# Three-layer gated graph network followed by residual graph attention

A Trainium2 kernel in Tile, and a series of changes to it. Each change is traced through the code, then its result is given.

The kernel takes 128 graphs in 32 groups of four and runs three recurrent graph layers and one attention layer with a residual on each group. Neighbour sums are matmuls over a 0/1 adjacency with float32 data split into three bf16 pieces, and the gate products use a seven-product block scheme accumulated in six named PSUM banks, with two more banks shared as `misc`. Transposes go through TensorE or through `dma_start_transpose` on 16-bit planes, while ScalarE, VectorE and GpSimd do the gates, norms and block sums. `Plan` records each operation with the buffers it reads and writes, and `Plan.run` lists the operations so that each follows its dependencies and each slot passes on only after all users of its previous buffer. The operations are then issued in that order under `tc.manual_schedule()`, and semaphores are derived from the accesses to the fixed tiles.

## The inputs

The reference program's inputs, by name, type and shape:

~~~text
x: float32 [128, 128, 256]
adj: int32 [128, 128, 128]
L0_gnn_weight: float32 [3, 256, 256]
L0_gnn_w_ih: float32 [768, 256]
L0_gnn_w_hh: float32 [768, 256]
L0_gnn_b_ih: float32 [768]
L0_gnn_b_hh: float32 [768]
L1_gnn_W: float32 [256, 256]
~~~

## The kernel

This version passes the check below.

~~~python
from contextlib import ExitStack
import concourse.bass as bass
import concourse.tile as tile
from concourse import mybir
from concourse.masks import make_identity
from concourse._compat import with_exitstack
F32 = mybir.dt.float32
BF16 = mybir.dt.bfloat16
I32 = mybir.dt.int32
U16 = mybir.dt.uint16
AF = mybir.ActivationFunctionType
OP = mybir.AluOpType
AX = mybir.AxisListType
P = 128
G = 4
EPS = 1e-5
ALPHA = 0.2
SETS = 4
EARLY = 3
SLOT = 18150
MARGIN = 5000
GATES = 18150
BIG = 3.0e38
class Buf:
    def __init__(self, tag, key, prev):
        self.tag, self.key, self.prev = tag, key, prev
        self.slot, self.accesses, self.left, self.users = None, [], 0, []
class Plan:
    LAG = {"PE": 250, "ACT": 300, "DVE": 300, "POOL": 300, "SP": 4000}
    def __init__(self, tags):
        self.tags = tags
        self.nodes, self.last, self.group, self.due, self.chain = [], {}, 0, 0, []
        self.marks, self.turns, self.waiting, self.phase = {}, [], {}, 0
    def buf(self, tag):
        n, kind = self.tags[tag]
        if kind == "free" or kind == "turn":
            b = Buf(tag, tag, None)
            if kind == "turn":
                self.waiting.setdefault(tag, []).append((self.phase, len(self.waiting.get(tag, ())), b))
            return b
        key = (tag, self.group % SETS if kind == "set" else 0)
        uses = self.last.setdefault(key, [])
        b = Buf(tag, key, uses[-n] if len(uses) >= n else None)
        b.slot = (key[1], len(uses) % n)
        uses.append(b)
        return b
    def op(self, eng, ns, fn, reads=(), writes=(), room=(), due=None, mark=None,
           turn=None, two=False, lag=None):
        i, deps = len(self.nodes), set()
        for b in room:
            if b.prev is not None:
                deps.update(a[0] for a in b.prev.accesses)
        for is_write, group in ((False, reads), (True, writes)):
            for item in group:
                b, lo, hi = item if isinstance(item, tuple) else (item, 0, 1 << 30)
                for j, w, l, h in b.accesses:
                    if (w or is_write) and l < hi and lo < h:
                        deps.add(j)
                if is_write and b.prev is not None:
                    deps.update(a[0] for a in b.prev.accesses)
        for is_write, group in ((False, reads), (True, writes)):
            for item in group:
                b, lo, hi = item if isinstance(item, tuple) else (item, 0, 1 << 30)
                b.accesses.append((i, is_write, lo, hi))
        deps.discard(i)
        bufs = {id(x[0] if isinstance(x, tuple) else x): (x[0] if isinstance(x, tuple) else x)
                for x in list(reads) + list(writes) + list(room)}
        free = [b for b in bufs.values() if self.tags[b.tag][1] in ("free", "turn")]
        for b in free:
            b.users.append(i)
            b.left += 1
        self.nodes.append([eng, ns, fn, deps, free, self.due if due is None else due,
                           two or eng == "POOL", self.LAG[eng] if lag is None else lag])
        if due is not None:
            self.chain.append(i)
        if mark is not None:
            self.marks[mark] = i
        if turn is not None:
            self.turns.append((i, turn))
    def run(self):
        nodes = self.nodes
        users = [[] for _ in nodes]
        for i, n in enumerate(nodes):
            for j in n[3]:
                users[j].append(i)
        chain = sorted(self.chain, key=lambda i: nodes[i][5], reverse=True)
        bound = set(chain)
        waiting = {t: [b for _, _, b in sorted(w, key=lambda x: x[:2], reverse=True)]
                   for t, w in self.waiting.items()}
        after = [list(u) for u in users]
        for tag, w in waiting.items():
            n = self.tags[tag][0]
            for b, nxt in zip(w[n:], w):
                for i in b.users:
                    after[i].append(nxt.users[0])
        left = [0] * len(nodes)
        for u in after:
            for j in u:
                left[j] += 1
        topo = [i for i, n in enumerate(left) if not n]
        for i in topo:
            for j in after[i]:
                left[j] -= 1
                if not left[j]:
                    topo.append(j)
        assert len(topo) == len(nodes)
        rank = [0] * len(nodes)
        def rank_all():
            for i in reversed(topo):
                eng, ns, due = nodes[i][0], nodes[i][1], nodes[i][5]
                gap = 0 if i in bound else MARGIN
                rank[i] = min([due] + [rank[u] - (0 if nodes[u][0] == eng != "SP" else nodes[i][7])
                                       - (gap if u in bound else 0) for u in after[i]]) - ns
        rank_all()
        missing = [len(n[3]) for n in nodes]
        behind = [(i, self.marks[mark]) for i, mark in self.turns if mark in self.marks]
        for i, j in behind:
            nodes[i][5] = rank[j] + nodes[i][1]
            users[j].append(i)
            missing[i] += 1
        rank_all()
        for i, _ in behind:
            rank[i] = -float("inf")
        ready = {e: [] for e in self.LAG}
        at = [0.0] * len(nodes)
        for i, n in enumerate(nodes):
            if not missing[i]:
                ready[n[0]].append(i)
        clock, port = dict.fromkeys(self.LAG, 0.0), 0.0
        slots = {t: [0.0] * n for t, (n, kind) in self.tags.items()
                 if kind in ("free", "turn")}
        order, end = [], 0.0
        while len(order) < len(nodes):
            best = None
            for e, pool in ready.items():
                if not pool:
                    continue
                starts = []
                for i in pool:
                    if i in bound and i != chain[-1]:
                        continue
                    t = max(clock[e], at[i], port if nodes[i][6] else 0.0)
                    for b in nodes[i][4]:
                        if b.slot is None:
                            t = max(t, min(slots[b.tag]))
                            if b.tag in waiting and waiting[b.tag][-1] is not b:
                                t = float("inf")
                    starts.append((t, i))
                first = min((t for t, _ in starts), default=float("inf"))
                if first == float("inf"):
                    continue
                i = min((i for t, i in starts if t <= first), key=lambda i: (rank[i], i))
                if best is None or first < best[0]:
                    best = (first, e, i)
            t, e, i = best
            ready[e].remove(i)
            if i in bound:
                chain.pop()
            n = nodes[i]
            clock[e] = t + n[1]
            if n[6]:
                port = clock[e]
            end = max(end, clock[e])
            for b in n[4]:
                if b.slot is None:
                    if b.tag in waiting:
                        waiting[b.tag].pop()
                    b.slot = (0, min(range(len(slots[b.tag])), key=lambda k: slots[b.tag][k]))
                    slots[b.tag][b.slot[1]] = float("inf")
                b.left -= 1
                b.done = max(getattr(b, "done", 0.0), clock[e] + n[7])
                if not b.left:
                    slots[b.tag][b.slot[1]] = b.done
            for u in users[i]:
                missing[u] -= 1
                at[u] = max(at[u], clock[e] + (0 if nodes[u][0] == e != "SP" else n[7]))
                if not missing[u]:
                    ready[nodes[u][0]].append(u)
            order.append(i)
        self.end, self.clock = end, clock
        return order
@with_exitstack
def kernel_body(
    ctx: ExitStack,
    tc: tile.TileContext,
    x: bass.AP,
    adj: bass.AP,
    weight: bass.AP,
    w_ih: bass.AP,
    w_hh: bass.AP,
    b_ih: bass.AP,
    b_hh: bass.AP,
    w_att: bass.AP,
    out: bass.AP,
):
    nc = tc.nc
    B, N, D = x.shape
    L = weight.shape[0]
    KD = D // P
    NG = B // G
    GN = G * N
    H = GN // 2
    assert N == P and D == 2 * P and B % G == 0
    const = ctx.enter_context(tc.tile_pool(name="const", bufs=1))
    work = ctx.enter_context(tc.tile_pool(name="work", bufs=1))
    banks = ctx.enter_context(tc.tile_pool(name="banks", bufs=1, space=bass.MemoryType.PSUM))
    BUFS = {
        "at": (1, "all", work, [P, G, N]), "a": (6, "all", work, [P, G, N]),
        "hT": (1, "set", work, [P, KD, GN]), "rows": (2, "turn", work, [P, G, D]),
        "pl": (1, "turn", work, [P, 2, 3, GN]), "plT": (2, "turn", work, [P, 2, 3, GN]),
        "r1": (1, "turn", work, [P, G, D]), "p3": (1, "turn", work, [P, G, D]),
        "hs": (2, "turn", work, [P, 4, H]), "aT": (2, "turn", work, [P, KD, GN]),
        "gs": (2, "turn", work, [P, 4, H]),
        "st": (8, "all", work, [P, G, 6]), "mv": (8, "all", work, [P, G, 2]),
        "rs": (8, "all", work, [P, G]), "nm": (8, "all", work, [P, G]),
        "s": (2, "all", work, [P, G]), "top": (2, "all", work, [P, G]),
        "low": (2, "all", work, [P, G]),
        "den": (2, "all", work, [P, G]), "rden": (2, "all", work, [P, G]),
        "x_rz": (1, "turn", banks, [P, 2, H]), "x_n": (1, "turn", banks, [P, 2, H]),
        "y_rz": (1, "turn", banks, [P, 2, H]), "y_n": (1, "turn", banks, [P, 2, H]),
        "q_rz": (1, "turn", banks, [P, 2, H]), "q_n": (1, "turn", banks, [P, 2, H]),
        "misc": (2, "free", banks, [P, 2, H]),
        "t2_rz": (1, "free", work, [P, 2, H]), "t2_n": (1, "free", work, [P, 2, H]),
        "t3_rz": (1, "free", work, [P, 2, H]), "t3_n": (1, "free", work, [P, 2, H]),
        "rz": (2, "free", work, [P, 2, G * D]),
        "u": (2, "free", work, [P, G * D]), "d": (3, "free", work, [P, GN]),
        "x1": (2, "all", work, [P, G, D]), "h1": (1, "all", work, [P, G, D]),
        "hw": (1, "all", work, [P, D]), "e": (2, "all", work, [P, G, N]),
        "eT": (1, "all", work, [P, G, N]), "uT": (2, "all", work, [P, KD, GN]),
        "s_hh": (1, "all", const, [P, 7, 3, P]), "s_x0": (1, "all", const, [P, 7, 3, P]),
        "s_x1": (1, "all", const, [P, 7, 3, P]), "s_x2": (1, "all", const, [P, 7, 3, P]),
        "bias_i": (1, "all", const, [P, 3 * KD]), "bias_h": (1, "all", const, [P, 3 * KD]),
        "bias_s": (1, "all", const, [P, 3 * KD]),
        "seed_x": (1, "all", const, [P, 4, P]), "seed_q": (1, "all", const, [P, 4, P]),
        "w1": (1, "all", const, [P, KD, D]), "w1_out": (1, "all", const, [P, KD]),
        "w1_sum": (1, "all", const, [P, D]),
    }
    DTYPE = {"at": I32, "a": BF16, "pl": U16, "plT": U16, "p3": BF16}
    phys = {}
    def make(tag, n, kind, pool, shape):
        for s in range(SETS if kind == "set" else 1):
            for k in range(n):
                phys[tag, s, k] = pool.tile(shape, DTYPE.get(tag, F32), name=f"{tag}_{s}{k}")
    for tag, spec in BUFS.items():
        make(tag, *spec)
    def ap(b):
        return phys[(b.tag,) + b.slot]
    plan = Plan({t: v[:2] for t, v in BUFS.items()})
    op, buf = plan.op, plan.buf
    ident = const.tile([P, P], F32, name="ident")
    make_identity(nc, ident)
    eps = const.tile([P, G], F32, name="eps")
    nc.vector.memset(eps, EPS)
    neghalf = const.tile([P, G], F32, name="neghalf")
    nc.vector.memset(neghalf, -0.5)
    for kind in ("y_rz", "y_n"):
        y = phys[kind, 0, 0].rearrange("p q n -> p (q n)")
        for c in range(GN // P):
            nc.tensor.matmul(y[:, c * P:(c + 1) * P], ident, ident, start=(c == 0), stop=True,
                             skip_group_check=True)
    W = {t: buf(t) for t in ("s_hh", "s_x0", "s_x1", "s_x2", "bias_i", "bias_h", "bias_s", "seed_x",
                             "seed_q", "w1", "w1_out", "w1_sum")}
    spare = ["misc", "x_rz", "misc", "x_n", "misc", "q_rz", "misc", "q_n"]
    def bank(early=True):
        spare.append(spare.pop(0))
        return buf(spare[-1] if early else "misc")
    def last(tag):
        plan.group = SETS - 1
        return buf(tag)
    def load(dst, get, src, ns=100):
        op("SP", ns, lambda: nc.sync.dma_start(get(dst), src), [], [dst])
    def plain(b):
        t = ap(b)
        return t if len(t.shape) == 2 else t.rearrange("p a b -> p (a b)")
    def nat(b):
        return plain(b)[:, :3 * KD * D].rearrange("p (c e) -> p c e", e=D)
    def turned(src, dst, evict):
        for k in range(KD):
            for a in range(2):
                ps = bank()
                def turn(k=k, a=a, ps=ps):
                    for c in range(3):
                        nc.tensor.transpose(flat(ps)[:, c * P:(c + 1) * P],
                                            nat(src)[:, 3 * a + c, k * P:(k + 1) * P], ident)
                op("PE", 330, turn, [src], [ps])
                to_sbuf(evict[(2 * k + a) % len(evict)], 3 * P, ps, dst[k], 3 * P * a)
    def to_sbuf(eng, cols, ps, dst, at):
        copy = nc.scalar.copy if eng == "ACT" else nc.vector.tensor_copy
        op(eng, 150 + cols, lambda: copy(plain(dst)[:, at:at + cols], flat(ps)[:, :cols]),
           [ps], [(dst, at, at + cols)])
    def block_sums(src, dst, eng, ns):
        tt = (nc.gpsimd if eng == "POOL" else nc.vector).tensor_tensor
        def block(j, k):
            return plain(src[k])[:, :3 * D].rearrange("p (g j m) -> p g j m", g=3, j=2)[:, :, j, :]
        for i, j, k in ((0, 0, 0), (1, 0, 1), (3, 1, 1)):
            op("ACT", 520, lambda i=i, j=j, k=k: nc.scalar.copy(ap(dst)[:, i], block(j, k)),
               [src[k]], [(dst, i, i + 1)])
        op(eng, ns, lambda: tt(ap(dst)[:, 4], block(1, 0), block(1, 1), OP.add),
           src, [(dst, 4, 5)])
        op(eng, ns, lambda: tt(ap(dst)[:, 5], ap(dst)[:, 4], block(0, 0), OP.subtract),
           [src[0], (dst, 4, 5)], [(dst, 5, 6)])
        op(eng, ns, lambda: tt(ap(dst)[:, 6], block(0, 0), block(1, 0), OP.subtract),
           [src[0]], [(dst, 6, 7)])
        op(eng, ns, lambda: tt(ap(dst)[:, 2], block(0, 1), ap(dst)[:, 5], OP.subtract),
           [src[1], (dst, 5, 6)], [(dst, 2, 3)])
    def weights():
        plan.due, plan.phase = 10 ** 9, -1
        w_hh_nat, w_ih_nat = buf("rz"), buf("rz")
        w_msg = [buf("e") for _ in range(L)]
        def square(b):
            return plain(b).rearrange("p (k e) -> p k e", k=KD)
        def load_msg(layer):
            op("SP", 1300, lambda: nc.sync.dma_start(
                square(w_msg[layer]), weight[layer].rearrange("(k p) e -> p k e", p=P)),
               [], [w_msg[layer]])
        plan.due = -10 ** 6
        load(w_ih_nat, nat, w_ih.rearrange("(c p) e -> p c e", p=P), 4000)
        load_msg(0)
        plan.due = 10 ** 9
        load(w_hh_nat, nat, w_hh.rearrange("(c p) e -> p c e", p=P), 4000)
        load_msg(1)
        for t, src in (("bias_i", b_ih), ("bias_h", b_hh)):
            load(W[t], ap, src.rearrange("(c p) -> p c", p=P), 500)
        op("DVE", 170, lambda: nc.vector.tensor_add(ap(W["bias_s"]), ap(W["bias_i"]),
                                                    ap(W["bias_h"])),
           [W["bias_i"], W["bias_h"]], [W["bias_s"]])
        w_hhT, w_ihT = [buf("u"), buf("u")], [buf("x1"), buf("x1")]
        turned(w_ih_nat, w_ihT, ("DVE", "ACT"))
        uT = [buf("uT"), buf("uT")]
        homes = [[buf("h1"), last("hT")] for _ in range(L)]
        for layer in range(L):
            if layer == 1:
                turned(w_hh_nat, w_hhT, ("DVE", "ACT"))
                block_sums(w_hhT, W["s_hh"], "POOL", 1000)
            wT, half, msg = uT[layer // 2], layer % 2, w_msg[layer]
            for e in range(KD):
                ps = bank(layer == 0)
                def turn(ps=ps, e=e, msg=msg):
                    for k in range(KD):
                        nc.tensor.transpose(flat(ps)[:, k * P:(k + 1) * P],
                                            square(msg)[:, k, e * P:(e + 1) * P], ident)
                op("PE", 220, turn, [msg], [ps])
                to_sbuf("ACT", D, ps, wT, half * GN + e * D)
            if layer == 0:
                load_msg(2)
            w_x = homes[layer]
            for k in range(KD):
                for g0, gn in ((0, 512), (512, 3 * D - 512)):
                    ps = bank(layer == 0)
                    def compose(k=k, g0=g0, gn=gn, ps=ps, wT=wT, half=half):
                        for e in range(KD):
                            nc.tensor.matmul(
                                flat(ps)[:, :gn],
                                ap(wT)[:, half, e * D + k * P:e * D + (k + 1) * P],
                                plain(w_ihT[e])[:, g0:g0 + gn], start=(e == 0), stop=(e == KD - 1))
                    op("PE", 4 * gn * 27 // 32, compose,
                       [(wT, half * GN, (half + 1) * GN)] + w_ihT, [ps])
                    to_sbuf("DVE", gn, ps, w_x[k], g0)
            block_sums(w_x, W[f"s_x{layer}"], *(("POOL", 1000) if layer else ("DVE", 560)))
        tmp = [buf("e"), buf("e"), buf("eT")]
        for t, i, b in ((tmp[0], 0, b_ih), (tmp[1], 0, b_hh), (tmp[2], 0, b_hh), (tmp[2], 1, b_ih)):
            n = t is tmp[2]
            op("SP", 500, lambda t=t, i=i, b=b, n=n: nc.sync.dma_start(
                plain(t)[:, i * D:(i + (1 if n else 2)) * D],
                (b[2 * D:] if n else b[:2 * D]).rearrange("(o c) -> o c", o=1)
                .to_broadcast([P, D if n else 2 * D])), [], [(t, i, i + 1)])
        def halves(t, j):
            return plain(t).rearrange("p (q j m) -> p q j m", q=2, j=2)[:, :, j, :]
        def seeds():
            nc.gpsimd.tensor_tensor(plain(tmp[0]), plain(tmp[0]), plain(tmp[1]), OP.add)
            for t, q in ((tmp[0], 0), (tmp[2], 2)):
                nc.gpsimd.tensor_copy(ap(W["seed_x"])[:, q:q + 2, :], halves(t, 0))
                nc.gpsimd.tensor_tensor(ap(W["seed_q"])[:, q:q + 2, :], halves(t, 1), halves(t, 0),
                                        OP.subtract)
        op("POOL", 4000, seeds, tmp, [W["seed_x"], W["seed_q"]] + tmp[:1])
        load(W["w1"], ap, w_att.rearrange("(k p) e -> p k e", p=P), 1300)
        op("DVE", 690, lambda: nc.vector.tensor_reduce(ap(W["w1_out"]), ap(W["w1"]), AX.X, OP.add),
           [W["w1"]], [W["w1_out"]])
        ps = bank(False)
        def turn():
            for k in range(KD):
                nc.tensor.transpose(flat(ps)[:, k * P:(k + 1) * P],
                                    ap(W["w1_out"])[:, k:k + 1].to_broadcast([P, P]), ident)
        op("PE", 220, turn, [W["w1_out"]], [ps])
        to_sbuf("ACT", D, ps, W["w1_sum"], 0)
    def normed(src, dst, lo=0, hi=G):
        st, mv, rs, nm = buf("st"), buf("mv"), buf("rs"), buf("nm")
        part = slice(lo, hi)
        for b in range(lo, hi):
            op("DVE", 415, lambda b=b: nc.vector.bn_stats(ap(st)[:, b, :], ap(src)[:, b, :]),
               [(src, b, b + 1)], [(st, b, b + 1)])
        def aggr():
            for b in range(lo, hi):
                nc.vector.bn_aggr(ap(mv)[:, b, :], ap(st)[:, b, :])
        op("DVE", 160 * (hi - lo), aggr, [st], [mv])
        def rstd():
            nc.gpsimd.tensor_tensor(ap(rs)[:, part], ap(mv)[:, part, 1], eps[:, part], OP.add)
            nc.gpsimd.tensor_tensor(ap(rs)[:, part], ap(rs)[:, part], neghalf[:, part], OP.pow)
        op("POOL", 1300, rstd, [mv], [rs])
        op("DVE", 170, lambda: nc.vector.scalar_tensor_tensor(
            ap(nm)[:, part], ap(mv)[:, part, 0], -1.0, ap(rs)[:, part], op0=OP.mult, op1=OP.mult),
           [mv, rs], [nm])
        for b in range(lo, hi):
            op("ACT", 600, lambda b=b: nc.scalar.activation(
                ap(dst)[:, b, :], ap(src)[:, b, :], AF.Relu, bias=ap(nm)[:, b:b + 1],
                scale=ap(rs)[:, b:b + 1]), [(src, b, b + 1), rs, nm], [(dst, b, b + 1)])
    def flat(b):
        return ap(b).rearrange("p q n -> p (q n)")
    def rows_to_T(src, dst):
        for k in range(KD):
            ps = buf("misc")
            def turn(k=k, ps=ps):
                for b in range(G):
                    nc.tensor.transpose(flat(ps)[:, b * N:(b + 1) * N],
                                        ap(src)[:, b, k * P:(k + 1) * P], ident)
            op("PE", 440, turn, [src], [ps], [dst])
            op("ACT", 590, lambda k=k, ps=ps: nc.scalar.copy(ap(dst)[:, k, :], flat(ps)),
               [ps], [(dst, 2 * k, 2 * k + 2)])
    def top(b):
        return ap(b).rearrange("p g d -> p (g d)").bitcast(BF16).rearrange(
            "p (g d two) -> p g d two", d=D, two=2)[:, :, :, 1]
    def halves_of(b, rows):
        flat16 = ap(b).rearrange("p a b -> p (a b)").bitcast(U16)
        if rows:
            return flat16.rearrange("p (g k m two) -> p k two g m", g=G, k=KD, two=2)
        return flat16.rearrange("p (k g m two) -> p k two g m", g=G, k=KD, two=2)
    def turned_halves(src, rows, dst):
        pl, plT = buf("pl"), buf("plT")
        def planes(b, k):
            return ap(b)[:, k, 0:2].rearrange("p two (g m) -> p two g m", g=G)
        for k in range(KD):
            units = [src] if rows else [(src, 2 * k, 2 * k + 2)]
            op("ACT", 960, lambda k=k: nc.scalar.copy(
                planes(pl, k), halves_of(src, rows)[:, k]), units, [(pl, k, k + 1)])
            transpose(pl, plT, k, 2)
            units = [(dst, 2 * k, 2 * k + 2)] if rows else [dst]
            op("ACT", 960, lambda k=k: nc.scalar.copy(
                halves_of(dst, not rows)[:, k], planes(plT, k)),
               [(plT, k, k + 1)], units)
    def transpose(pl, plT, k, n):
        op("SP", 100, lambda: nc.sync.dma_start_transpose(
            ap(plT)[:, k, 0:n].rearrange("p c (m q) -> p (c m) q", q=P),
            ap(pl)[:, k, 0:n].rearrange("p c m -> p (c m)")), [(pl, k, k + 1)], [(plT, k, k + 1)],
           lag=4500)
    def parts_of(rows):
        r1, p3 = buf("r1"), buf("p3")
        for n in range(2):
            part = slice(2 * n, 2 * n + 2)
            op("POOL", 1106, lambda part=part: nc.gpsimd.tensor_tensor(
                ap(r1)[:, part], ap(rows)[:, part], top(rows)[:, part], OP.subtract),
               [(rows, 2 * n, 2 * n + 2)], [(r1, n, n + 1)])
            op("POOL", 1050, lambda part=part: nc.gpsimd.tensor_tensor(
                ap(p3)[:, part], ap(r1)[:, part], top(r1)[:, part], OP.subtract),
               [(r1, n, n + 1)], [(p3, n, n + 1)])
        return (lambda i, b, k: (top(rows), top(r1), ap(p3))[i][:, b, k * P:(k + 1) * P],
                lambda k: [rows, r1, p3])
    def turned_parts(hT):
        pl, plT = buf("pl"), buf("plT")
        def part(b, k, i):
            return ap(b)[:, k, i].bitcast(BF16)
        for k in range(KD):
            r = buf("d")
            op("ACT", 620, lambda k=k: nc.scalar.copy(part(pl, k, 0), ap(hT)[:, k]),
               [(hT, 2 * k, 2 * k + 2)], [(pl, k, k + 1)])
            op("POOL", 1150, lambda k=k, r=r: nc.gpsimd.tensor_tensor(
                ap(r), ap(hT)[:, k], part(pl, k, 0), OP.subtract),
               [(hT, 2 * k, 2 * k + 2), (pl, k, k + 1)], [r])
            op("ACT", 620, lambda k=k, r=r: nc.scalar.copy(part(pl, k, 1), ap(r)),
               [r], [(pl, k, k + 1)])
            op("POOL", 1150, lambda k=k, r=r: nc.gpsimd.tensor_tensor(
                part(pl, k, 2), ap(r), part(pl, k, 1), OP.subtract), [r], [(pl, k, k + 1)])
            transpose(pl, plT, k, 3)
        return (lambda i, b, k: part(plT, k, i)[:, b * P:(b + 1) * P],
                lambda k: [(plT, k, k + 1)])
    def edge_sums(parts, a, dst):
        part, reads = parts
        for k in range(KD):
            ps = buf("misc")
            def edges(k=k, ps=ps):
                for b in range(G):
                    for i in range(3):
                        nc.tensor.matmul(flat(ps)[:, b * N:(b + 1) * N], part(i, b, k),
                                         ap(a)[:, b, :], start=(i == 0), stop=(i == 2))
            op("PE", 700, edges, reads(k) + [a], [ps], [dst])
            op("ACT", 590, lambda k=k, ps=ps: nc.scalar.copy(ap(dst)[:, k, :], flat(ps)),
               [ps], [(dst, 2 * k, 2 * k + 2)])
    def weighted(m, a, dst, lo, hi):
        n, cols = hi - lo, slice(lo * N, hi * N)
        for k in range(KD):
            ps = buf("misc")
            def sums(k=k, ps=ps):
                for b in range(lo, hi):
                    nc.tensor.matmul(flat(ps)[:, b * N:(b + 1) * N],
                                     ap(m)[:, b, k * P:(k + 1) * P], ap(a)[:, b, :],
                                     start=True, stop=True)
            op("PE", 225 * n, sums, [(m, lo, hi), (a, lo, hi)], [ps], [dst])
            units = (dst, 2 * k, 2 * k + 2) if n == G else (dst, 2 * k + lo // 2, 2 * k + hi // 2)
            op("ACT", 190 + 100 * n, lambda k=k, ps=ps: nc.scalar.copy(
                ap(dst)[:, k, cols], flat(ps)[:, cols]), [ps], [units])
    def node_sums(t, w, eng, cost, half):
        sub = (nc.gpsimd if eng == "POOL" else nc.vector).tensor_tensor
        def blocks():
            return ap(t).rearrange("p k (n m) -> p (k n) m", n=2)
        op(eng, cost, lambda: sub(ap(w)[:, 0:2, :], blocks()[:, 1::2, :], blocks()[:, 0:2, :],
                                  OP.subtract), [t], [(w, 0, 2)], two=True)
        op(eng, half, lambda: sub(ap(w)[:, 2, :], ap(w)[:, 1, :], blocks()[:, 0, :], OP.add),
           [t, (w, 1, 2)], [(w, 2, 3)], two=True)
        op(eng, half, lambda: sub(ap(w)[:, 3, :], blocks()[:, 2, :], ap(w)[:, 2, :], OP.subtract),
           [t, (w, 2, 3)], [(w, 3, 4)], two=True)
    DATA = [None, 0, 2, 3, 7, 4, 6, 5]
    R, Z, NN = 0, 1, 2
    def product(bank, i, parts, first, rows=False):
        def unit(t, w):
            return (t, DATA[i], DATA[i] + 1) if DATA[i] < 4 else (w, DATA[i] - 4, DATA[i] - 3)
        def source(t, w):
            if DATA[i] < 4:
                return ap(t)[:, DATA[i] // 2, (DATA[i] % 2) * H:(DATA[i] % 2 + 1) * H]
            return ap(w)[:, DATA[i] - 4, :]
        todo = []
        for term in range(max(len(p) for _, p in parts)):
            todo.append([(half, q) + p[term] for half, (q, p) in enumerate(parts) if term < len(p)])
        if len(todo) == 1:
            todo = [[m] for m in todo[0]]
        for c, chunk in enumerate(todo):
            def mm(c=c, chunk=chunk):
                for m, (half, q, w, t, sums) in enumerate(chunk):
                    nc.tensor.matmul(ap(bank)[:, half, :], ap(w)[:, i - 1, q, :], source(t, sums),
                                     start=(first and c == 0 and m == 0), stop=False,
                                     skip_group_check=True)
            def mm_rows(chunk=chunk):
                half, q, w, t, sums = chunk[0]
                for m in range(2):
                    nc.tensor.matmul(
                        ap(bank)[:, m, half * P:(half + len(chunk)) * P],
                        source(t, sums)[:, m * N:(m + 1) * N],
                        ap(w)[:, i - 1, q:q + len(chunk), :].rearrange("p q m -> p (q m)"),
                        start=False, stop=False, skip_group_check=True)
            plan.cursor += 432 * len(chunk) * SLOT // GATES
            op("PE", 432 * len(chunk), mm_rows if rows else mm,
               [unit(t, s) for _, _, _, t, s in chunk] + [(w, i - 1, i) for _, _, w, _, _ in chunk],
               [bank], due=plan.cursor)
    def products(layer, hT, hs, aT, gs, rows=False):
        five, seven, three, four = (7, 5, 4, 3) if rows else (5, 7, 3, 4)
        state, edges = (W["s_hh"], hT, hs), (W[f"s_x{layer}"], aT, gs)
        kinds = (("rz", ((R, (state, edges)), (Z, (state, edges)))),
                 ("n", ((NN, (state,)), (NN, (edges,)))))
        X, Y, Q, T2, T3 = ({} for _ in range(5))
        def seed(b, kind, t):
            q = 0 if kind == "rz" else 2
            op("ACT", 590, lambda: nc.scalar.copy(
                ap(b), ap(t)[:, q:q + 2].rearrange("p (o q) m -> p o (q m)", o=1)
                .to_broadcast([P, 2, 2 * P])), [t], [b])
        def put(t, y):
            op("ACT", 590, lambda: nc.scalar.copy(ap(t), ap(y)), [y], [t])
        def add(t, q):
            op("DVE", 690, lambda: nc.vector.tensor_tensor(ap(t), ap(t), ap(q), OP.add), [q], [t])
        for kind, parts in kinds:
            X[kind], Y[kind] = buf("x_" + kind), buf("y_" + kind)
            if rows:
                seed(X[kind], kind, W["seed_x"])
            product(X[kind], 1, parts, not rows, rows=rows)
            op("ACT", 590, lambda x=X[kind], y=Y[kind]: nc.scalar.copy(ap(y), ap(x)),
               [X[kind]], [Y[kind]], mark=(plan.group, layer, kind))
        for kind, parts in kinds:
            Q[kind] = buf("q_" + kind)
            if rows:
                seed(Q[kind], kind, W["seed_q"])
            product(Q[kind], five, parts, not rows, rows=rows)
        for kind, parts in kinds:
            product(Y[kind], 6, parts, False, rows=rows)
            T2[kind] = buf("t2_" + kind)
            put(T2[kind], Y[kind])
        for kind, parts in kinds:
            product(Y[kind], seven, parts, False, rows=rows)
            T3[kind] = buf("t3_" + kind)
            put(T3[kind], Y[kind])
            add(T3[kind], Q[kind])
        for kind, parts in kinds:
            product(X[kind], 2, parts, False, rows=rows)
        for kind, parts in kinds:
            product(Y[kind], four, parts, False, rows=rows)
        for kind, parts in kinds:
            product(Q[kind], three, parts, False, rows=rows)
            add(T2[kind], Q[kind])
        y, t2 = ((0, 1), (1, 0)) if rows else ((1, 0), (0, 1))
        return (1, 1, T3), (0, 0, X), y + (Y,), t2 + (T2,)
    def gru(layer, hT, hs, aT, gs):
        blocks = products(layer, hT, hs, aT, gs)
        rz, u = buf("rz"), buf("u")
        def view(b, q=None):
            t = ap(b) if q is None else ap(b)[:, q]
            return t.rearrange("p (j n m) -> p j n m", j=KD, n=2)
        for j, n, src in blocks:
            cr, cz, cn, i = j, KD + j, 2 * KD + j, 2 * j + n
            s_rz, nn = src["rz"], src["n"]
            op("ACT", 511, lambda j=j, n=n, s_rz=s_rz, c=cr: nc.scalar.activation(
                view(rz, 0)[:, j, n, :], ap(s_rz)[:, 0, :], AF.Sigmoid, bias=ap(W["bias_s"])[:, c:c + 1]),
               [s_rz, W["bias_s"]], [(rz, i, i + 1)])
            op("DVE", 480, lambda j=j, n=n, nn=nn, c=cn: nc.vector.scalar_tensor_tensor(
                view(u)[:, j, n, :], ap(nn)[:, 0, :], ap(W["bias_h"])[:, c:c + 1], view(rz, 0)[:, j, n, :],
                op0=OP.add, op1=OP.mult), [nn, (rz, i, i + 1), W["bias_h"]], [(u, i, i + 1)],
               two=nn.tag[0] == "t")
            op("DVE", 422, lambda j=j, n=n, nn=nn: nc.vector.tensor_tensor(
                view(u)[:, j, n, :], view(u)[:, j, n, :], ap(nn)[:, 1, :], OP.add),
               [nn], [(u, i, i + 1)], two=nn.tag[0] == "t")
            op("ACT", 500, lambda j=j, n=n, s_rz=s_rz, c=cz: nc.scalar.activation(
                view(rz, 1)[:, j, n, :], ap(s_rz)[:, 1, :], AF.Sigmoid, bias=ap(W["bias_s"])[:, c:c + 1]),
               [s_rz, W["bias_s"]], [(rz, 4 + i, 5 + i)])
        for j in (1, 0):
            d, lo, hi = buf("d"), 2 * j, 2 * j + 2
            cols = slice(j * GN, (j + 1) * GN)
            op("ACT", 723, lambda j=j, cols=cols: nc.scalar.activation(
                ap(u)[:, cols], ap(u)[:, cols], AF.Tanh,
                bias=ap(W["bias_i"])[:, 2 * KD + j:2 * KD + j + 1]), [W["bias_i"]], [(u, lo, hi)])
            op("DVE", 690, lambda j=j, d=d, cols=cols: nc.vector.tensor_tensor(
                ap(d), ap(hT)[:, j, :], ap(u)[:, cols], OP.subtract),
               [(hT, lo, hi), (u, lo, hi)], [d], two=True)
            op("DVE", 690, lambda d=d, cols=cols: nc.vector.tensor_tensor(
                ap(d), ap(d), ap(rz)[:, 1, cols], OP.mult), [(rz, 4 + lo, 4 + hi)], [d], two=True)
            op("DVE", 690, lambda j=j, d=d, cols=cols: nc.vector.tensor_tensor(
                ap(hT)[:, j, :], ap(u)[:, cols], ap(d), OP.add), [(u, lo, hi), d], [(hT, lo, hi)], two=True)
    def gru_rows(layer, hT, hs, aT, gs, rows, x1):
        blocks = products(layer, hT, hs, aT, gs, rows=True)
        rz, u = buf("rz"), buf("u")
        def view(b):
            return ap(b).rearrange("p (g d) -> p g d", g=G)
        for j, n, src in blocks:
            i = 2 * n + j
            outs, graphs = slice(j * P, (j + 1) * P), slice(2 * n, 2 * n + 2)
            s_rz, nn = src["rz"], src["n"]
            op("ACT", 700, lambda outs=outs, graphs=graphs, s_rz=s_rz: nc.scalar.activation(
                ap(rz).rearrange("p q (g d) -> p g q d", g=G)[:, graphs, :, outs],
                ap(s_rz).rearrange("p g (q m) -> p g q m", q=2), AF.Sigmoid),
               [s_rz], [(rz, i, i + 1), (rz, 4 + i, 5 + i)])
            op("DVE", 422, lambda outs=outs, graphs=graphs, nn=nn: nc.vector.tensor_tensor(
                view(u)[:, graphs, outs], ap(nn)[:, :, 0:P],
                ap(rz)[:, 0].rearrange("p (g d) -> p g d", g=G)[:, graphs, outs], OP.mult),
               [nn, (rz, i, i + 1)], [(u, i, i + 1)], two=nn.tag[0] == "t")
            op("DVE", 422, lambda outs=outs, graphs=graphs, nn=nn: nc.vector.tensor_tensor(
                view(u)[:, graphs, outs], view(u)[:, graphs, outs], ap(nn)[:, :, P:2 * P], OP.add),
               [nn], [(u, i, i + 1)], two=nn.tag[0] == "t")
        for n in (1, 0):
            d, lo, hi = buf("d"), 2 * n, 2 * n + 2
            cols = slice(n * GN, (n + 1) * GN)
            def part(b, lo=lo, hi=hi):
                return ap(b)[:, lo:hi, :].rearrange("p g d -> p (g d)")
            op("ACT", 723, lambda cols=cols: nc.scalar.activation(
                ap(u)[:, cols], ap(u)[:, cols], AF.Tanh), [], [(u, lo, hi)])
            op("DVE", 690, lambda d=d, cols=cols, part=part: nc.vector.tensor_tensor(
                ap(d), part(rows), ap(u)[:, cols], OP.subtract), [(rows, lo, hi), (u, lo, hi)], [d], two=True)
            op("POOL", 1290, lambda cols=cols, part=part: nc.gpsimd.tensor_tensor(
                part(x1), part(x1), ap(u)[:, cols], OP.add),
               [(u, lo, hi)], [(x1, lo, hi)])
            op("DVE", 690, lambda d=d, cols=cols: nc.vector.tensor_tensor(
                ap(d), ap(d), ap(rz)[:, 1, cols], OP.mult), [(rz, 4 + lo, 4 + hi)], [d], two=True)
            op("DVE", 690, lambda d=d, part=part: nc.vector.tensor_tensor(
                part(x1), part(x1), ap(d), OP.add), [d], [(x1, lo, hi)], two=True)
    turns = [(0, 0), (1, 0), (2, 0), (0, 1), (1, 1), (3, 0), (0, 2), (2, 1), (1, 2)]
    for g in range(4, NG - 3):
        turns += [(g, 0), (g - 1, 1), (g - 2, 2)]
    turns += [(NG + i, layer) for i, layer in (
        (-3, 0), (-2, 0), (-4, 1), (-5, 2), (-1, 0), (-3, 1), (-4, 2), (-2, 1), (-1, 1), (-3, 2),
        (-2, 2), (-1, 2))]
    assert sorted(turns) == [(g, layer) for g in range(NG) for layer in range(L)]
    def phase(g, layer):
        return turns.index((g, layer))
    def group(g):
        graphs = slice(g * G, (g + 1) * G)
        plan.phase = phase(g, 0)
        plan.due = (plan.phase - 1) * SLOT
        rows0, at, a, hT = buf("rows"), buf("at"), buf("a"), buf("hT")
        op("SP", 100, lambda: nc.sync.dma_start(ap(rows0), x[graphs].rearrange("b n d -> n b d")),
           [], [rows0])
        op("SP", 100, lambda: nc.sync.dma_start(ap(at), adj[graphs].rearrange("b n m -> n b m")),
           [], [at])
        op("DVE", 420, lambda: nc.vector.tensor_scalar(ap(a), ap(at), 0.0, None,
                                                       op0=OP.not_equal), [at], [a])
        plan.due = (phase(g, L - 1) + 2) * SLOT
        normed(rows0, rows0)
        for layer in range(L):
            plan.phase = phase(g, layer)
            if layer == 0:
                if g < EARLY:
                    rows_to_T(rows0, hT)
                else:
                    turned_halves(rows0, True, hT)
                parts = parts_of(rows0)
            elif layer < L - 1:
                parts = turned_parts(hT)
            else:
                rows, x1, h1 = buf("rows"), buf("x1"), buf("h1")
                turned_halves(hT, False, rows)
                parts = parts_of(rows)
                op("SP", 100, lambda: nc.sync.dma_start(
                    ap(x1), x[graphs].rearrange("b n d -> n b d")), [], [x1])
            hs, aT, gs = buf("hs"), buf("aT"), buf("gs")
            node_sums(hT, hs, "POOL", 1390, 940)
            edge_sums(parts, a, aT)
            node_sums(aT, gs, "DVE", 690, 440)
            plan.cursor = plan.phase * SLOT
            if layer < L - 1:
                gru(layer, hT, hs, aT, gs)
        plan.due = (phase(g, L - 1) + 3) * SLOT
        gru_rows(L - 1, hT, hs, aT, gs, rows, x1)
        for lo, hi in ((0, G),) if g < NG - 1 else ((G // 2, G), (0, G // 2)):
            attention(g, a, x1, h1, lo, hi)
    def attention(g, a, x1, h1, lo, hi):
        part, n = slice(lo, hi), hi - lo
        w1, w1_sum = W["w1"], W["w1_sum"]
        normed(x1, h1, lo, hi)
        s = buf("s")
        for b in range(lo, hi):
            hw = buf("hw")
            op("DVE", 520, lambda b=b, hw=hw: nc.vector.scalar_tensor_tensor(
                ap(hw), ap(h1)[:, b, :], 1.0, ap(w1_sum), op0=OP.mult, op1=OP.mult,
                accum_out=ap(s)[:, b:b + 1]), [(h1, b, b + 1), w1_sum], [hw, (s, b, b + 1)],
               two=True)
        e, top, low, den, rden = (buf(t) for t in ("e", "top", "low", "den", "rden"))
        def wide(t):
            return ap(t)[:, part, None].to_broadcast([P, n, N])
        def es():
            return ap(e)[:, part]
        def small(t):
            return ap(t)[:, part]
        cost = 155 + 134 * n
        op("DVE", 150 + 66 * n, lambda: nc.vector.tensor_scalar(
            es(), ap(a)[:, part], 0.0, -BIG, op0=OP.is_equal, op1=OP.mult), [(a, lo, hi)], [e])
        s_all = buf("misc")
        def turn_s():
            for b in range(lo, hi):
                nc.tensor.transpose(flat(s_all)[:, b * N:(b + 1) * N],
                                    ap(s)[:, b:b + 1].to_broadcast([P, P]), ident)
        def spread():
            return flat(s_all)[:, lo * N:hi * N].rearrange("p (b n) -> p b n", n=N)
        op("PE", 110 * n, turn_s, [s], [s_all], [e])
        op("DVE", cost, lambda: nc.vector.tensor_tensor(es(), es(), spread(), OP.add), [s_all], [e])
        op("DVE", cost, lambda: nc.vector.tensor_tensor(es(), es(), wide(s), OP.add), [s], [e],
           two=True)
        op("DVE", cost, lambda: nc.vector.scalar_tensor_tensor(
            es(), es(), ALPHA, es(), op0=OP.mult, op1=OP.max), [], [e], two=True)
        op("DVE", cost, lambda: nc.vector.tensor_reduce(small(top), es(), AX.X, OP.max),
           [e], [top])
        op("DVE", 150, lambda: nc.vector.tensor_scalar(
            small(low), small(top), -BIG / 1e3, -1.0, op0=OP.max, op1=OP.mult), [top], [low])
        def exps():
            for b in range(lo, hi):
                nc.scalar.activation(ap(e)[:, b, :], ap(e)[:, b, :], AF.Exp, bias=ap(low)[:, b:b + 1],
                                     accum_out=ap(den)[:, b:b + 1])
        op("ACT", 2600 + 580 * n, exps, [low], [e, den], turn=(g + 2, 1, "rz"))
        op("DVE", 170, lambda: nc.vector.reciprocal(small(rden), small(den)), [den], [rden])
        p_e, eT, uT = buf("misc"), buf("eT"), buf("uT")
        def turn():
            for b in range(lo, hi):
                nc.tensor.transpose(flat(p_e)[:, b * N:(b + 1) * N], ap(e)[:, b, :], ident)
        op("PE", 110 * n, turn, [e], [p_e], [eT])
        op("ACT", 190 + 100 * n, lambda: nc.scalar.copy(
            ap(eT)[:, part].rearrange("p b n -> p (b n)"), flat(p_e)[:, lo * N:hi * N]),
           [p_e], [(eT, lo, hi)])
        weighted(h1, eT, uT, lo, hi)
        for m in range(lo, hi, 2):
            ps = buf("misc")
            def rows_product(m=m, ps=ps):
                for b in range(2):
                    for k in range(KD):
                        nc.tensor.matmul(ap(ps)[:, b, :], ap(uT)[:, k, (m + b) * N:(m + b + 1) * N],
                                         ap(w1)[:, k, :], start=(k == 0), stop=(k == KD - 1))
            op("PE", 4 * 432, rows_product,
               [(uT, m // 2, m // 2 + 1), (uT, 2 + m // 2, 3 + m // 2), w1], [ps])
            for b in range(2):
                op("DVE", 480, lambda b=b, i=m + b, ps=ps: nc.vector.scalar_tensor_tensor(
                    ap(x1)[:, i, :], ap(ps)[:, b, :], ap(rden)[:, i:i + 1], ap(x1)[:, i, :],
                    op0=OP.mult, op1=OP.add), [ps, rden], [(x1, m + b, m + b + 1)])
        op("SP", 100, lambda: nc.sync.dma_start(
            out[g * G + lo:g * G + hi].rearrange("b n d -> n b d"), ap(x1)[:, part]),
           [(x1, lo, hi)], [])
    weights()
    for g in range(NG):
        plan.group = g
        group(g)
    with tc.manual_schedule():
        for i in plan.run():
            plan.nodes[i][2]()
_INS = ['x', 'adj', 'L0_gnn_weight', 'L0_gnn_w_ih', 'L0_gnn_w_hh', 'L0_gnn_b_ih', 'L0_gnn_b_hh', 'L1_gnn_W']
_OUTS = [((128, 128, 256), 'float32')]
def kernel(**inputs):
    import numpy as _np
    import concourse.bacc as _bacc
    import concourse.tile as _tile
    from concourse import mybir as _mybir
    from concourse.bass_utils import run_bass_kernel_spmd as _run
    nc = _bacc.Bacc("TRN2", target_bir_lowering=False, num_devices=1)
    arrays, args = {}, []
    for name in _INS:
        a = _np.ascontiguousarray(inputs[name])
        arrays[f"in_{name}_dram"] = a
        args.append(nc.dram_tensor(f"in_{name}_dram", a.shape, _mybir.dt.from_np(a.dtype), kind="ExternalInput").ap())
    for i, (shape, dtype) in enumerate(_OUTS):
        dt = _mybir.dt.from_np(_np.dtype(dtype))
        args.append(nc.dram_tensor(f"out_{i}_dram", shape, dt, kind="ExternalOutput").ap())
    with _tile.TileContext(nc) as tc:
        kernel_body(tc, *args)
    r = _run(nc, [arrays], core_ids=[0])
    got = tuple(r.results[0][f"out_{i}_dram"] for i in range(len(_OUTS)))
    return got[0]
~~~

## The check

Each version is built for the chip and then run in the instruction-level simulator with its race detector on. The run must end, and the outputs must be finite and agree with the reference within bounds. A version can fail by a data race (a PSUM bank conflict among them), a semaphore race, a deadlock, NaN or inf, wrong values, a read of memory that it has not written, or a refusal by the build. The simulator fills memory that was never written with NaN and refuses most reads of bytes that still belong to an earlier tile. Tile gives a tile its slot at its first write; tiles of one tag take their slots in the order in which the code first writes them, while other ready work may be reordered; a deadlock over slots is found when the kernel is built.

## Change 1, to the kernel above

~~~diff
--- before.py
+++ after.py
@@ -206,8 +206,8 @@
     banks = ctx.enter_context(tc.tile_pool(name="banks", bufs=1, space=bass.MemoryType.PSUM))
     BUFS = {
         "at": (1, "all", work, [P, G, N]), "a": (6, "all", work, [P, G, N]),
-        "hT": (1, "set", work, [P, KD, GN]), "rows": (2, "turn", work, [P, G, D]),
-        "pl": (1, "turn", work, [P, 2, 3, GN]), "plT": (2, "turn", work, [P, 2, 3, GN]),
+        "hT": (1, "set", work, [P, KD, GN]), "rows": (3, "turn", work, [P, G, D]),
+        "pl": (1, "turn", work, [P, 2, 3, GN]), "plT": (1, "turn", work, [P, 2, 3, GN]),
         "r1": (1, "turn", work, [P, G, D]), "p3": (1, "turn", work, [P, G, D]),
         "hs": (2, "turn", work, [P, 4, H]), "aT": (2, "turn", work, [P, KD, GN]),
         "gs": (2, "turn", work, [P, 4, H]),
@@ -744,9 +744,9 @@
             small(low), small(top), -BIG / 1e3, -1.0, op0=OP.max, op1=OP.mult), [top], [low])
         def exps():
             for b in range(lo, hi):
-                nc.scalar.activation(ap(e)[:, b, :], ap(e)[:, b, :], AF.Exp, bias=ap(low)[:, b:b + 1],
-                                     accum_out=ap(den)[:, b:b + 1])
-        op("ACT", 2600 + 580 * n, exps, [low], [e, den], turn=(g + 2, 1, "rz"))
+                nc.scalar.activation(ap(e)[:, b, :], ap(e)[:, b, :], AF.Exp, bias=ap(low)[:, b:b + 1])
+        op("ACT", 2600 + 390 * n, exps, [low], [e], turn=(g + 2, 1, "rz"))
+        op("DVE", cost, lambda: nc.vector.tensor_reduce(small(den), es(), AX.X, OP.add), [e], [den])
         op("DVE", 170, lambda: nc.vector.reciprocal(small(rden), small(den)), [den], [rden])
         p_e, eT, uT = buf("misc"), buf("eT"), buf("uT")
         def turn():
~~~

The change gives rows three slots and plT one, and replaces the accumulator output of the Exp activations with a DVE tensor_reduce of e into den. Two things are to be checked: whether Plan.run can order all operations with each plT's first write after the previous plT's last read, and whether den receives the complete row sums of the exponentiated e before reciprocal reads it.

`buf("pl"), buf("plT")` are taken together, at most once per phase. Each plT has four users: two transposes write it, and two ACT copies or two `edges` groups read it. With n = 1, `zip(w[n:], w)` puts all four before the next plT's first user, and `slots` holds infinity until `b.left` is 0.

Those users also need pl, aT, rows or hT. The first three are handed on in the same phase order. From group 4 on, hT of group g waits for phase (g - 4, 2), which `turns` places before (g, 0). Each of these waits points to an earlier phase, and `edges` takes its misc slot together with aT, so no circle forms. The third rows slot only removes waits.

`exps` declares a write of the whole of e. The new `tensor_reduce` declares a read of e and a write of den, so it follows all n Exp activations. `es()` is [P, n, N], and `AX.X` folds the 128 columns into `small(den)`, [P, n]. `reciprocal` reads den, so it comes after. The next buffer in that e slot waits for the reduce through `b.prev`. The sums are complete.

Verdict: it passes the check.

Result: the version passed the check.

## Change 2, to the kernel above

~~~diff
--- before.py
+++ after.py
@@ -214,7 +214,7 @@
         "st": (8, "all", work, [P, G, 6]), "mv": (8, "all", work, [P, G, 2]),
         "rs": (8, "all", work, [P, G]), "nm": (8, "all", work, [P, G]),
         "s": (2, "all", work, [P, G]), "top": (2, "all", work, [P, G]),
-        "low": (2, "all", work, [P, G]),
+        "low": (2, "all", work, [P, G]), "some": (2, "all", work, [P, G]),
         "den": (2, "all", work, [P, G]), "rden": (2, "all", work, [P, G]),
         "x_rz": (1, "turn", banks, [P, 2, H]), "x_n": (1, "turn", banks, [P, 2, H]),
         "y_rz": (1, "turn", banks, [P, 2, H]), "y_n": (1, "turn", banks, [P, 2, H]),
@@ -235,7 +235,7 @@
         "w1": (1, "all", const, [P, KD, D]), "w1_out": (1, "all", const, [P, KD]),
         "w1_sum": (1, "all", const, [P, D]),
     }
-    DTYPE = {"at": I32, "a": BF16, "pl": U16, "plT": U16, "p3": BF16}
+    DTYPE = {"at": I32, "a": BF16, "pl": BF16, "plT": BF16, "p3": BF16}
     phys = {}
     def make(tag, n, kind, pool, shape):
         for s in range(SETS if kind == "set" else 1):
~~~

The change declares a two-slot tag "some" that no operation uses, and changes the dtype of pl and plT from U16 to BF16. Two things are to be checked: whether the never-written "some" tiles leave the allocation and build valid, and whether the copies in turned_halves between U16 views and the planes of pl and plT carry every 16-bit pattern unchanged.

`make` creates two "some" tiles of [P, G] float32, 16 bytes per partition each. Before padding they add 32 bytes to about 200,700 per partition, under the roughly 208 KiB that are usable. A tile takes its slot at its first write, so unwritten tiles order nothing. The allocation stays valid.

`halves_of` views float32 data as U16, and `nc.scalar.copy` moves it into `planes(pl, k)`, now BF16. The Trainium skill's ScalarE page gives that engine FP32 internal compute, so the copy carries the integer value, not the bits. BF16 keeps eight significant bits, so integers from 16384 to 32767 survive only as multiples of 128.

Take 2.5, whose upper half is 0x4020 = 16416. It is stored as 16384 or 16512. The second copy turns that back into U16 as 0x4000 or 0x4080, which reads as 2.0 or 4.0. `turned_halves(hT, False, rows)` does this for every group in the last layer, and `gru_rows` blends those rows into x1. The output is far from the reference.

Verdict: it gives wrong values.

Result: the version gave wrong values.

~~~text
output 0 (128, 128, 256): relative error 2.053e-01 (under 2e-2 is asked for); farthest at (35, 96, 0): 0.3179420232772827 for 2.7489676475524902
~~~

## Change 3, on top of change 1

~~~diff
--- before.py
+++ after.py
@@ -18,7 +18,7 @@
 SETS = 4
 EARLY = 3
 SLOT = 18150
-MARGIN = 5000
+MARGIN = 8000
 GATES = 18150
 BIG = 3.0e38
 class Buf:
@@ -208,6 +208,7 @@
         "at": (1, "all", work, [P, G, N]), "a": (6, "all", work, [P, G, N]),
         "hT": (1, "set", work, [P, KD, GN]), "rows": (3, "turn", work, [P, G, D]),
         "pl": (1, "turn", work, [P, 2, 3, GN]), "plT": (1, "turn", work, [P, 2, 3, GN]),
+        "pe": (1, "all", work, [P, 2, G * N]), "peT": (1, "all", work, [P, 2, G * N]),
         "r1": (1, "turn", work, [P, G, D]), "p3": (1, "turn", work, [P, G, D]),
         "hs": (2, "turn", work, [P, 4, H]), "aT": (2, "turn", work, [P, KD, GN]),
         "gs": (2, "turn", work, [P, 4, H]),
@@ -224,7 +225,7 @@
         "t3_rz": (1, "free", work, [P, 2, H]), "t3_n": (1, "free", work, [P, 2, H]),
         "rz": (2, "free", work, [P, 2, G * D]),
         "u": (2, "free", work, [P, G * D]), "d": (3, "free", work, [P, GN]),
-        "x1": (2, "all", work, [P, G, D]), "h1": (1, "all", work, [P, G, D]),
+        "x1": (3, "all", work, [P, G, D]), "h1": (1, "all", work, [P, G, D]),
         "hw": (1, "all", work, [P, D]), "e": (2, "all", work, [P, G, N]),
         "eT": (1, "all", work, [P, G, N]), "uT": (2, "all", work, [P, KD, GN]),
         "s_hh": (1, "all", const, [P, 7, 3, P]), "s_x0": (1, "all", const, [P, 7, 3, P]),
@@ -401,7 +402,7 @@
             ap(nm)[:, part], ap(mv)[:, part, 0], -1.0, ap(rs)[:, part], op0=OP.mult, op1=OP.mult),
            [mv, rs], [nm])
         for b in range(lo, hi):
-            op("ACT", 600, lambda b=b: nc.scalar.activation(
+            op("ACT", 520, lambda b=b: nc.scalar.activation(
                 ap(dst)[:, b, :], ap(src)[:, b, :], AF.Relu, bias=ap(nm)[:, b:b + 1],
                 scale=ap(rs)[:, b:b + 1]), [(src, b, b + 1), rs, nm], [(dst, b, b + 1)])
     def flat(b):
@@ -430,11 +431,11 @@
             return ap(b)[:, k, 0:2].rearrange("p two (g m) -> p two g m", g=G)
         for k in range(KD):
             units = [src] if rows else [(src, 2 * k, 2 * k + 2)]
-            op("ACT", 960, lambda k=k: nc.scalar.copy(
+            op("ACT", 1045, lambda k=k: nc.scalar.copy(
                 planes(pl, k), halves_of(src, rows)[:, k]), units, [(pl, k, k + 1)])
             transpose(pl, plT, k, 2)
             units = [(dst, 2 * k, 2 * k + 2)] if rows else [dst]
-            op("ACT", 960, lambda k=k: nc.scalar.copy(
+            op("ACT", 1340, lambda k=k: nc.scalar.copy(
                 halves_of(dst, not rows)[:, k], planes(plT, k)),
                [(plT, k, k + 1)], units)
     def transpose(pl, plT, k, n):
@@ -700,7 +701,7 @@
             plan.cursor = plan.phase * SLOT
             if layer < L - 1:
                 gru(layer, hT, hs, aT, gs)
-        plan.due = (phase(g, L - 1) + 3) * SLOT
+        plan.due = min(phase(g, L - 1) + 3, len(turns) + 0.5) * SLOT
         gru_rows(L - 1, hT, hs, aT, gs, rows, x1)
         for lo, hi in ((0, G),) if g < NG - 1 else ((G // 2, G), (0, G // 2)):
             attention(g, a, x1, h1, lo, hi)
@@ -745,17 +746,21 @@
         def exps():
             for b in range(lo, hi):
                 nc.scalar.activation(ap(e)[:, b, :], ap(e)[:, b, :], AF.Exp, bias=ap(low)[:, b:b + 1])
-        op("ACT", 2600 + 390 * n, exps, [low], [e], turn=(g + 2, 1, "rz"))
+        op("ACT", 2570 * (g < NG - 1) + 320 * n, exps, [low], [e], turn=(g + 2, 1, "rz"))
         op("DVE", cost, lambda: nc.vector.tensor_reduce(small(den), es(), AX.X, OP.add), [e], [den])
         op("DVE", 170, lambda: nc.vector.reciprocal(small(rden), small(den)), [den], [rden])
-        p_e, eT, uT = buf("misc"), buf("eT"), buf("uT")
-        def turn():
-            for b in range(lo, hi):
-                nc.tensor.transpose(flat(p_e)[:, b * N:(b + 1) * N], ap(e)[:, b, :], ident)
-        op("PE", 110 * n, turn, [e], [p_e], [eT])
-        op("ACT", 190 + 100 * n, lambda: nc.scalar.copy(
-            ap(eT)[:, part].rearrange("p b n -> p (b n)"), flat(p_e)[:, lo * N:hi * N]),
-           [p_e], [(eT, lo, hi)])
+        eT, uT = buf("eT"), buf("uT")
+        if g < NG - 2:
+            turned_weights(e, eT)
+        else:
+            p_e = buf("misc")
+            def turn():
+                for b in range(lo, hi):
+                    nc.tensor.transpose(flat(p_e)[:, b * N:(b + 1) * N], ap(e)[:, b, :], ident)
+            op("PE", 110 * n, turn, [e], [p_e], [eT])
+            op("ACT", 190 + 100 * n, lambda: nc.scalar.copy(
+                ap(eT)[:, part].rearrange("p b n -> p (b n)"), flat(p_e)[:, lo * N:hi * N]),
+               [p_e], [(eT, lo, hi)])
         weighted(h1, eT, uT, lo, hi)
         for m in range(lo, hi, 2):
             ps = buf("misc")
@@ -773,6 +778,16 @@
         op("SP", 100, lambda: nc.sync.dma_start(
             out[g * G + lo:g * G + hi].rearrange("b n d -> n b d"), ap(x1)[:, part]),
            [(x1, lo, hi)], [])
+    def turned_weights(e, eT):
+        pe, peT = buf("pe"), buf("peT")
+        def halves(t):
+            return ap(t).rearrange("p g n -> p (g n)").bitcast(U16).rearrange(
+                "p (m two) -> p two m", two=2)
+        op("ACT", 1045, lambda: nc.scalar.copy(ap(pe), halves(e)), [e], [pe])
+        op("SP", 100, lambda: nc.sync.dma_start_transpose(
+            ap(peT).rearrange("p two (g q) -> p (two g) q", q=P),
+            ap(pe).rearrange("p two m -> p (two m)")), [pe], [peT])
+        op("ACT", 1340, lambda: nc.scalar.copy(halves(eT), ap(peT)), [peT], [eT])
     weights()
     for g in range(NG):
         plan.group = g
~~~

The change turns e through pe, peT and a DMA transpose for all but the last two groups, adds a third x1 slot, and adjusts modelled costs, MARGIN and a due time. Two things are to be checked: whether all const and work tiles, with pe, peT and x1, fit in SBUF, and whether pe and peT have an element type that dma_start_transpose accepts.

Shape times element size over the const and work tags of `BUFS`, with ident, eps and neghalf, gives 198,672 bytes per partition for the version it starts from. The third x1 slot adds 4,096. pe and peT, [P, 2, G * N] with 1,024 elements each, add 8,192 at four bytes. The total is 210,960, and rounding small tiles up to 32 bytes adds 496. The usable space is about 208 KiB, or about 212,800 bytes, so the tiles fit.

`make` takes each type from `DTYPE.get(tag, F32)`. `DTYPE` names at, a, pl, plT and p3, so pe and peT become float32 tiles. `nc.scalar.copy(ap(pe), halves(e))` is legal: it converts U16 values into float32. The next operation hands `dma_start_transpose` a [128, 1024] float32 source and a [128, 8, 128] float32 destination.

The Trainium skill's DMA page restricts the crossbar transpose to 2-byte elements, and these have four. `turned_weights` runs for every g below `NG - 2`, 30 of the 32 groups. The build stops when it emits the first of these transposes.

Verdict: the build refuses it.

Result: the version was refused by the build.

~~~text
AssertionError: Unsupported dtype dt.float32
  line 816, in kernel: kernel_body(tc, *args)
  line 797, in kernel_body: plan.nodes[i][2]()
  line 787, in <lambda>: op("SP", 100, lambda: nc.sync.dma_start_transpose(
~~~

## Change 4, to the kernel above

~~~diff
--- before.py
+++ after.py
@@ -456,21 +456,19 @@
                 lambda k: [rows, r1, p3])
     def turned_parts(hT):
         pl, plT = buf("pl"), buf("plT")
-        def part(b, k, i):
-            return ap(b)[:, k, i].bitcast(BF16)
         for k in range(KD):
             r = buf("d")
-            op("ACT", 620, lambda k=k: nc.scalar.copy(part(pl, k, 0), ap(hT)[:, k]),
+            op("ACT", 620, lambda k=k: nc.scalar.copy(ap(pl)[:, k, 0], ap(hT)[:, k]),
                [(hT, 2 * k, 2 * k + 2)], [(pl, k, k + 1)])
             op("POOL", 1150, lambda k=k, r=r: nc.gpsimd.tensor_tensor(
-                ap(r), ap(hT)[:, k], part(pl, k, 0), OP.subtract),
+                ap(r), ap(hT)[:, k], ap(pl)[:, k, 0], OP.subtract),
                [(hT, 2 * k, 2 * k + 2), (pl, k, k + 1)], [r])
-            op("ACT", 620, lambda k=k, r=r: nc.scalar.copy(part(pl, k, 1), ap(r)),
+            op("ACT", 620, lambda k=k, r=r: nc.scalar.copy(ap(pl)[:, k, 1], ap(r)),
                [r], [(pl, k, k + 1)])
             op("POOL", 1150, lambda k=k, r=r: nc.gpsimd.tensor_tensor(
-                part(pl, k, 2), ap(r), part(pl, k, 1), OP.subtract), [r], [(pl, k, k + 1)])
+                ap(pl)[:, k, 2], ap(r), ap(pl)[:, k, 1], OP.subtract), [r], [(pl, k, k + 1)])
             transpose(pl, plT, k, 3)
-        return (lambda i, b, k: part(plT, k, i)[:, b * P:(b + 1) * P],
+        return (lambda i, b, k: ap(plT)[:, k, i, b * P:(b + 1) * P],
                 lambda k: [(plT, k, k + 1)])
     def edge_sums(parts, a, dst):
         part, reads = parts
@@ -502,11 +500,11 @@
         def blocks():
             return ap(t).rearrange("p k (n m) -> p (k n) m", n=2)
         op(eng, cost, lambda: sub(ap(w)[:, 0:2, :], blocks()[:, 1::2, :], blocks()[:, 0:2, :],
-                                  OP.subtract), [t], [(w, 0, 2)], two=True)
+                                  OP.subtract), [t], [(w, 0, 2)])
         op(eng, half, lambda: sub(ap(w)[:, 2, :], ap(w)[:, 1, :], blocks()[:, 0, :], OP.add),
-           [t, (w, 1, 2)], [(w, 2, 3)], two=True)
+           [t, (w, 1, 2)], [(w, 2, 3)])
         op(eng, half, lambda: sub(ap(w)[:, 3, :], blocks()[:, 2, :], ap(w)[:, 2, :], OP.subtract),
-           [t, (w, 2, 3)], [(w, 3, 4)], two=True)
+           [t, (w, 2, 3)], [(w, 3, 4)])
     DATA = [None, 0, 2, 3, 7, 4, 6, 5]
     R, Z, NN = 0, 1, 2
     def product(bank, i, parts, first, rows=False):
~~~

The change removes the BF16 bitcast from the accesses to pl and plT in turned_parts, and drops two=True from the node_sums operations. Two things are to be checked: whether the three pieces stored in pl and read from plT by edge_sums are BF16 values that sum to hT, and whether the order planned without two=True still respects every dependency of hs and gs.

`DTYPE` makes pl and plT U16, and the bitcast was what gave `turned_parts` BF16 views of them. Now `nc.scalar.copy(ap(pl)[:, k, 0], ap(hT)[:, k])` writes a U16 tile. The transposes move 2-byte elements and take U16. The returned lambda then gives `ap(plT)[:, k, i, b * P:(b + 1) * P]`, also U16.

In `edge_sums` that slice is the stationary operand: `nc.tensor.matmul(flat(ps)[:, b * N:(b + 1) * N], part(i, b, k),` against the BF16 `a`. The Trainium skill's TensorE page names BF16, FP8, fp32 and UINT8 operands, and no uint16 one. A uint16 lhsT is not a matmul type, so the build refuses this call at the first layer-1 `edges`. A second fault lies behind it: the copies convert hT by value into unsigned integers, losing fractions and signs. It is never met, because nothing runs.

For hs and gs, `two` sets only `nodes[i][6]`, which moves the modelled `port` clock. Dependencies sit in `nodes[i][3]`, and a node still waits until `missing` is 0. That place holds, but the build has already stopped.

Verdict: the build refuses it.

Result: the version was refused by the build.

~~~text
AssertionError: Invalid lhsT dtype uint16
  line 799, in kernel: kernel_body(tc, *args)
  line 780, in kernel_body: plan.nodes[i][2]()
  line 480, in edges: nc.tensor.matmul(flat(ps)[:, b * N:(b + 1) * N], part(i, b, k),
~~~

## Change 5, on top of change 1

~~~diff
--- before.py
+++ after.py
@@ -224,7 +224,7 @@
         "t3_rz": (1, "free", work, [P, 2, H]), "t3_n": (1, "free", work, [P, 2, H]),
         "rz": (2, "free", work, [P, 2, G * D]),
         "u": (2, "free", work, [P, G * D]), "d": (3, "free", work, [P, GN]),
-        "x1": (2, "all", work, [P, G, D]), "h1": (1, "all", work, [P, G, D]),
+        "x1": (3, "all", work, [P, G, D]), "h1": (1, "all", work, [P, G, D]),
         "hw": (1, "all", work, [P, D]), "e": (2, "all", work, [P, G, N]),
         "eT": (1, "all", work, [P, G, N]), "uT": (2, "all", work, [P, KD, GN]),
         "s_hh": (1, "all", const, [P, 7, 3, P]), "s_x0": (1, "all", const, [P, 7, 3, P]),
@@ -434,7 +434,7 @@
                 planes(pl, k), halves_of(src, rows)[:, k]), units, [(pl, k, k + 1)])
             transpose(pl, plT, k, 2)
             units = [(dst, 2 * k, 2 * k + 2)] if rows else [dst]
-            op("ACT", 960, lambda k=k: nc.scalar.copy(
+            op("ACT", 1340, lambda k=k: nc.scalar.copy(
                 halves_of(dst, not rows)[:, k], planes(plT, k)),
                [(plT, k, k + 1)], units)
     def transpose(pl, plT, k, n):
@@ -669,10 +669,8 @@
         plan.phase = phase(g, 0)
         plan.due = (plan.phase - 1) * SLOT
         rows0, at, a, hT = buf("rows"), buf("at"), buf("a"), buf("hT")
-        op("SP", 100, lambda: nc.sync.dma_start(ap(rows0), x[graphs].rearrange("b n d -> n b d")),
-           [], [rows0])
-        op("SP", 100, lambda: nc.sync.dma_start(ap(at), adj[graphs].rearrange("b n m -> n b m")),
-           [], [at])
+        load(rows0, ap, x[graphs].rearrange("b n d -> n b d"), 512)
+        load(at, ap, adj[graphs].rearrange("b n m -> n b m"), 256)
         op("DVE", 420, lambda: nc.vector.tensor_scalar(ap(a), ap(at), 0.0, None,
                                                        op0=OP.not_equal), [at], [a])
         plan.due = (phase(g, L - 1) + 2) * SLOT
~~~

The change adds a third x1 slot, raises one modelled copy cost in turned_halves, and issues the rows0 and at loads through load with larger modelled times. Two things are to be checked: whether each x1 slot, including those used as w_ihT, is rewritten only after its previous buffer's last access, and whether load binds each group's own destination and source and records the same write.

`weights` takes the first two x1 buffers as `w_ihT`, and group g takes buffer g + 2. With n = 3 the slot is `len(uses) % n` and `prev` is `uses[-n]`, so both name the same slot. Group 0 gets slot 2 with no predecessor, groups 1 and 2 follow the two `w_ihT` buffers, and group g follows group g - 3 after that.

The x1 load declares a write, so it depends on every entry of `b.prev.accesses`. `weights()` and group g - 3, including its output DMA, are fully recorded before that load is. The list is therefore complete, and no slot is rewritten early. The tile brings the total to 202,768 bytes per partition, under about 212,800.

`load` is a function, so dst, get and src belong to each call. It records `[], [dst]`, the same write as the lines it replaces. `get(dst)` runs after `plan.run()` has returned, when rows0 has its slot. The figures 512, 256 and 1340 change modelled clocks and ranks, and so the listed order, which still follows `missing` and `slots`. The DVE compare and `normed` still depend on these loads.

Verdict: it passes the check.

Result: the version passed the check.
